# A change to a kernel

A Trainium2 kernel in raw Bass. Each change is traced through the code before it is run; then its result is given, and at the end why.

## The inputs

From the reference program:

~~~python
kernel_name = 'mk_gnn_ffn_d2_gnn_r32_44c3b0'
~~~

The reference program's inputs, by name, type and shape:

~~~text
x: float32 [3125, 256]
src: int32 [53125]
dst: int32 [53125]
edge_attr_64: float32 [53125, 64]
L0_gnn_Wq: float32 [256, 256]
L0_gnn_Wk: float32 [256, 256]
L0_gnn_Wv: float32 [256, 256]
L0_gnn_We: float32 [64, 8]
L0_gnn_Wo: float32 [256, 256]
L0_gnn_bo: float32 [256]
L0_ffn_W1: float32 [256, 1024]
L0_ffn_b1: float32 [1024]
L0_ffn_Wg: float32 [1024, 8]
L0_ffn_bg: float32 [8]
L0_ffn_Wd: float32 [8, 1024, 256]
L0_ffn_bd: float32 [8, 256]
L1_gnn_W1: float32 [256, 256]
L1_gnn_W2: float32 [256, 256]
L1_gnn_b: float32 [256]
L1_ffn_Wr: float32 [256, 8]
L1_ffn_br: float32 [8]
L1_ffn_ln_g: float32 [8, 256]
L1_ffn_ln_b: float32 [8, 256]
L1_ffn_W1: float32 [8, 256, 1024]
L1_ffn_b1: float32 [8, 1024]
L1_ffn_W2: float32 [8, 1024, 256]
L1_ffn_b2: float32 [8, 256]
~~~

## The kernel

This version passes the check below. Parts that the changes do not touch are left out, as marked.

~~~python
from contextlib import ExitStack
import concourse.bass as bass
from concourse import mybir
F32 = mybir.dt.float32
BF16 = mybir.dt.bfloat16
I32 = mybir.dt.int32
ALU = mybir.AluOpType
ACT = mybir.ActivationFunctionType
AX = mybir.AxisListType
N_NODES, D = 3125, 256
N_EDGES, ED = 53125, 64
H, DH = 8, 32
X, C = 8, 1024
P = 125
T = N_NODES // P
G = 5
NG = T // G
J = N_EDGES // P
EITER = J // (G * G)
KD, KC = D // 128, C // 128
S = 128
NB0 = (N_NODES + X * (S - 1)) // S
NB1 = (2 * N_NODES + X * (S - 1)) // S
# ... lines 24 to 29 left out
class Order:
    def __init__(self, sem):
        self.sem, self.n, self.base = sem, 0, 0
    def link(self, eng, ins):
        ins.then_inc(self.sem, 1)
        self.n += 1
        eng.wait_ge(self.sem, self.base + self.n)
    def turn(self, i, per):
        self.base, self.start, self.per = i * per, self.n, per
    def leave(self, turns):
        assert self.n - self.start == self.per, (self.n - self.start, self.per)
        self.base, self.n = 0, self.start + turns * self.per
def build(nc, x, src, dst, edge_attr_64, L0_gnn_Wq, L0_gnn_Wk, L0_gnn_Wv, L0_gnn_We, L0_gnn_Wo, L0_gnn_bo,
          L0_ffn_W1, L0_ffn_b1, L0_ffn_Wg, L0_ffn_bg, L0_ffn_Wd, L0_ffn_bd, L1_gnn_W1, L1_gnn_W2, L1_gnn_b,
          L1_ffn_Wr, L1_ffn_br, L1_ffn_ln_g, L1_ffn_ln_b, L1_ffn_W1, L1_ffn_b1, L1_ffn_W2, L1_ffn_b2, out):
    top = ExitStack()
    def sb(ctx, name, shape, dt=F32):
        return ctx.enter_context(nc.sbuf_tensor(name, shape, dt))
    def ps(ctx, name, shape, dt=F32):
        return ctx.enter_context(nc.psum_tensor(name, shape, dt))
    def sem(name):
        return top.enter_context(nc.semaphore(name))
    def dram(name, shape, dt=F32):
        return nc.dram_tensor(name, shape, dt, kind="Internal").ap()
    def rows_of_tiles(a):
        return a.rearrange("(t p) d -> p t d", p=P)
    with top:
        q_rows = dram("q_rows", [N_NODES, D])
        k_rows = dram("k_rows", [N_NODES, D])
# ... lines 59 to 67 stand in the diff
        ident = sb(top, "ident", [128, 128])
        iota_row = sb(top, "iota_row", [P, P])
        before = sb(top, "before", [P, P])
        ones = sb(top, "ones", [128, 128])
# ... lines 72 to 76 left out
        carry_on = sb(top, "carry_on", [P, T, P])
        counts = sb(top, "counts", [P, 2, T])
        has_in = sb(top, "has_in", [P, T])
# ... lines 80 to 88 stand in the diff
        rstd = sb(top, "rstd", [P, G])
        root_t = sb(top, "root_t", [P, T])
        tile_n = sb(top, "tile_n", [P, G, D])
        exp_par = sb(top, "exp_par", [128, X, KC + 2 * KD])
        b1_0 = sb(top, "b1_0", [128, KC])
        dve_order = Order(sem("dve_order"))
        act_order = Order(sem("act_order"))
        pool_order = Order(sem("pool_order"))
        carrier = sem("carrier")
# ... lines 98 to 105 left out
        def normalise(v, src_tile, dst_tile):
            v.sem_inc(carrier, 1)
            for u in range(G):
                last = nc.vector.bn_stats(stats[:, u, :], src_tile(u))
            dve_order.link(v, last)
            v.sem_inc(carrier, 1)
            for u in range(G):
                last = nc.vector.bn_aggr(mean_var[:, u, :], stats[:, u, :])
            dve_order.link(v, last)
            dve_order.link(v, nc.vector.tensor_scalar(variance[:], mean_var[:, :, 1], LN_EPS, None, ALU.add))
            inverse_root(v, rstd[:], variance[:], root_t[:, 0:G])
            for u in range(G):
                last = nc.vector.tensor_scalar(dst_tile(u), src_tile(u), mean_var[:, u, 0:1], rstd[:, u:u + 1],
                                               ALU.subtract, ALU.mult)
            return last
        def turn_tiles(pe, psum, tiles):
            for n in range(G * KD):
                u, k = n // KD, n % KD
                last = nc.tensor.transpose(psum[:, n // 4, (n % 4) * P:(n % 4 + 1) * P],
                                           tiles[:, u, k * 128:(k + 1) * 128], ident[0:P, 0:P])
            return last
        def fetch_turned(tT, psum):
            for b in range(3):
                n = min(4, G * KD - 4 * b)
                last = nc.scalar.activation(tT[:, 4 * b:4 * b + n, :].rearrange("p n c -> p (n c)"),
                                            psum[:, b, 0:n * P], ACT.Copy)
            return last
        s_x, s_edges, s_w0, s_par, s_zero, s_fill = (sem(n) for n in ("x_loaded", "edges_loaded", "qkv_w_loaded", "par_loaded",
                                                     "zeros_made", "slots_filled"))
# ... lines 135 to 137 left out
        with ExitStack() as st:
# ... lines 139 to 142 left out
            par = sb(st, "par", [X * KC, 4, 128])
# ... lines 144 to 151 left out
            def _(sp):
# ... lines 153 to 157 left out
                with sp.Fori(0, NG) as i:
                    sp.wait_ge(s_qk0e, (i + 1) * G + G)
                    for n, rows in enumerate((q_rows, k_rows)):
                        sp.dma_start(rows_of_tiles(rows)[:, bass.ds(i * G, G), :],
                                     qk[:, bass.ds(i * G, G), n * D:(n + 1) * D]).then_inc(s_qst, 16)
                sp.wait_ge(s_qst, 32 * NG)
                sp.wait_ge(s_edges, 32)
            @block.gpsimd
            def _(pool):
                nc.gpsimd.memset(zeros[:], 0.0).then_inc(s_zero, 1)
                nc.gpsimd.memset(ones[:], 1.0).then_inc(s_const, 1)
                pool_order.link(pool, nc.gpsimd.memset(ident[:], 0.0))
                nc.gpsimd.affine_select(out=ident[:], in_=ident[:], compare_op=ALU.not_equal, fill=1.0, base=0,
                                        pattern=[[-1, 128]], channel_multiplier=1).then_inc(s_const, 1)
                pool_order.link(pool, nc.gpsimd.memset(before[:], 1.0))
                nc.gpsimd.affine_select(out=before[:], in_=before[:], compare_op=ALU.is_gt, fill=0.0, base=0,
                                        pattern=[[1, P]], channel_multiplier=-1).then_inc(s_const, 1)
# ... lines 175 to 180 left out
            @block.scalar
            def _(act):
                for n, (a, r) in enumerate(((L1_ffn_b1, "e (c f) -> (e c) f"), (L1_ffn_ln_g, "e (c f) -> (e c) f"),
# ... lines 184 to 190 stand in the diff
                        act.dma_start(flat[:, at:at + n], zeros[:, 0:n]).then_inc(s_fill, 16)
                act.sem_inc(s_qk0e, G)
                with act.Fori(0, NG) as i:
                    act.wait_ge(s_tr0, i + 1)
                    fetch_turned(tT, psT).then_inc(s_t0, 1)
                    for u in range(G):
                        act.wait_ge(s_qk0, i * G + u + 1)
                        act.sem_inc(carrier, 1)
                        nc.scalar.activation(qk[:, bass.ds(i * G + u, 1), 0:D].rearrange("p a d -> p (a d)"),
# ... lines 200 to 206 stand in the diff
                pe.wait_ge(s_par, 64)
                for n in range(4):
                    last = nc.tensor.transpose(psP[:, par_at[n]:par_at[n] + par_rows[n]], par[0:par_rows[n], n, :],
# ... lines 210 to 212 left out
                with pe.Fori(0, NG) as i:
                    pe.wait_ge(s_n0, i + 1)
                    turn_tiles(pe, psT, tile_n).then_inc(s_tr0, 1)
# ... lines 216 to 382 left out
        with ExitStack() as st:
# ... lines 384 to 448 left out
            def _(v):
# ... lines 450 to 515 left out
                link(nc.vector.tensor_tensor(den[:], den[:], has_in[:].unsqueeze(2).to_broadcast([P, T, H]), ALU.mult))
                link(nc.vector.tensor_tensor(den[:], den[:], psO[0:P, 0:T * H].rearrange("p (t h) -> p t h", h=H), ALU.add))
# ... lines 518 to 533 stand in the diff
            psT = ps(st, "psT3", [128, 3, 512])
            psO = ps(st, "psO3", [128, 3 * 512])
            psH = ps(st, "psH3", [128, 2, 512])
            psG = psO[0:P, G * D:G * D + G * X]
            block = st.enter_context(nc.Block())
            @block.sync
            def _(sp):
                sp.dma_start(wo[:], L0_gnn_Wo.rearrange("(k p) d -> p k d", p=128)).then_inc(s_w3, 16)
# ... lines 542 to 603 stand in the diff
                            pe.wait_ge(s_ge3, i * 2 * KC + n - 1)
                        for k in range(KD):
                            last = nc.tensor.matmul(psH[:, n % 2, 0:HALF[f]], w1[:, k, m * 128:(m + 1) * 128],
                                                    nT[:, k, f * HALF[0]:f * HALF[0] + HALF[f]],
                                                    start=(k == 0), stop=(k == KD - 1))
                        last.then_inc(s_h3, 1)
                    pe.wait_ge(s_ge3, (i + 1) * 2 * KC)
                    for u in range(G):
                        for m in range(KC):
# ... lines 613 to 619 stand in the diff
            with ExitStack() as st:
                e3 = sb(st, name + "e3", [P, T, X])
# ... lines 622 to 624 left out
                both = sb(st, name + "both", [P, T, X])
# ... lines 626 to 628 left out
                one_row = sb(st, name + "ones", [P, T])
                step = sb(st, name + "step", [P, X, T])
# ... lines 631 to 638 stand in the diff
                @block.gpsimd
# ... lines 640 to 646 stand in the diff
                        for t in range(T):
                            nc.gpsimd.indirect_dma_start(out=xg, out_offset=bass.IndirectOffsetOnAxis(
                                ap=slot_i[:, k, t:t + 1], axis=0), in_=n_sb[:, t, :], in_offset=None).then_inc(s_scat, 16)
# ... lines 650 to 660 left out
                @block.vector
                def _(v):
# ... lines 663 to 668 stand in the diff
                    link(nc.vector.tensor_reduce(col[:, 0, :], prob[:], AX.X, ALU.add))
                    link(nc.vector.reciprocal(col[:, 0, :], col[:, 0, :]))
                    link(nc.vector.tensor_tensor(prob[:], prob[:], over_e(0), ALU.mult))
# ... lines 672 to 701 left out
                    for k in range(picks):
                        link(nc.vector.tensor_tensor(work[:], run[:], pick[:, k], ALU.mult))
                        link(nc.vector.tensor_reduce(slot_f[:, k, :], work[:], AX.X, ALU.add))
# ... lines 705 to 726 stand in the diff
                yr = [sb(st, f"{name}yr_{n}", [S, D]) for n in range(2)]
                par = [sb(st, f"{name}par_{n}", [128, KC + 2 * KD]) for n in range(2)]
                psT = ps(st, name + "psT", [128, 2, 512])
                psH = [ps(st, f"{name}psH{n}", [128, C]) for n in range(2)]
                psY = ps(st, name + "psY", [128, 2, 512])
                exp_flat = exp_par[:].rearrange("p e c -> p (e c)")
                npar = KC + 2 * KD
                block = st.enter_context(nc.Block())
# ... lines 735 to 834 stand in the diff
        with ExitStack() as st:
            yt = sb(st, "yt6", [P, T, D])
# ... lines 837 to 869 left out
        with ExitStack() as st:
# ... lines 871 to 891 left out
            def _(v):
# ... lines 893 to 895 left out
                with v.Fori(0, EITER) as i:
                    dve_order.turn(i, G * (G - 1))
                    for g in range(G):
# ... lines 899 to 911 left out
                        ins.then_inc(s_acc, 1)
                        v.wait_ge(s_acc, i * G + g + 2)
                        v.sem_inc(s_free7, 1)
                dve_order.leave(EITER)
            @block.sync
            def _(sp):
                sp.sem_inc(s_accfree, G)
                to = run_rows.rearrange("(p j) d -> p j d", p=P)
                with sp.Fori(0, EITER) as i:
                    for g in range(G):
                        sp.wait_ge(s_acc, i * G + g + 2)
                        for a, b in HALVES:
# ... lines 924 to 940 stand in the diff
            carry_stage = sb(st, "carry_stage", [P, G, P])
            tS = sb(st, "tS8", [128, G * KD, P])
            tQ = sb(st, "tQ8", [128, G * KD, P])
            psT = ps(st, "psT8", [128, 3, 512])
            psO = ps(st, "psO8", [128, 3 * 512])
            psG = ps(st, "psG8", [128, 512])
            block = st.enter_context(nc.Block())
            @block.sync
            def _(sp):
                sp.dma_start(wg1[:], L1_gnn_W1.rearrange("(k p) d -> p k d", p=128)).then_inc(s_w8, 16)
# ... lines 951 to 959 stand in the diff
                    nc.gpsimd.indirect_dma_start(out=gr[:, t, :], out_offset=None, in_=run_rows,
                                                 in_offset=bass.IndirectOffsetOnAxis(ap=end_i[:, t:t + 1], axis=0))\
# ... lines 962 to 1038 stand in the diff
        s_y1, s_o11, s_out = [sem(f"y1_{n}_gathered") for n in range(2)], sem("o11_ready"), sem("out_stored")
        with ExitStack() as st:
            yt = sb(st, "yt11", [P, 2, T, D])
# ... lines 1042 to 1085 left out
~~~

## The check

Each version is built for the chip and then run in the instruction-level simulator with its race detector on. The run must end, and the outputs must be finite and agree with the reference within bounds. A version can fail by a data race, a semaphore race, a deadlock, NaN or inf, wrong values, a read of memory that it has not written, or a refusal by the build. The simulator fills memory that was never written with NaN and refuses most reads of bytes that still belong to an earlier tile. The race detector takes semaphore waits and drains, with what follows from them, as order. Queue order serves between TensorE's matmuls and transposes, except in the row-tile case below; on another engine it does not order a compute instruction's write after an earlier compute instruction's read, whatever the distance. It also counts as data races, when nothing orders them, two engines on one PSUM bank and 32-partition quadrant, reads included; two matmuls from different row tiles of one tiling mode into one bank and quadrant; and two Pool instructions in which different Q7 cores both read or both write the same 16 partitions, the cores being counted from each operand's start partition. A wait on an engine's compute instruction covers its earlier compute instructions. Most reads of SBUF or PSUM bytes last written under another tensor's name are refused, padding included.

## Change 1, to the kernel above

~~~diff
--- before.py
+++ after.py
@@ -59,9 +59,9 @@
         expsum_rows = dram("expsum_rows", [N_EDGES, H])
         f_rows = dram("f_rows", [N_NODES, D])
         run_rows = dram("run_rows", [N_EDGES, D])
-        xg0 = dram("xg0", [(NB0 + 1) * S, D])
+        xg0 = dram("xg0", [NB0 * S, D])
         yg0 = dram("yg0", [NB0 * S, D])
-        xg1 = dram("xg1", [(NB1 + 1) * S, D])
+        xg1 = dram("xg1", [NB1 * S, D])
         yg1 = dram("yg1", [NB1 * S, D])
         x_sb = sb(top, "x_sb", [P, T, D])
         n_sb = sb(top, "n_sb", [P, T, D])
@@ -80,9 +80,10 @@
         rsq_deg = sb(top, "rsq_deg", [P, T])
         end_i = sb(top, "end_i", [P, T], I32)
         logits = sb(top, "logits", [P, T, X])
+        gate_b = sb(top, "gate_b", [P, X])
         gate = sb(top, "gate", [P, 2, T])
         slot_i = sb(top, "slot_i", [P, 2, T], I32)
-        block_e = sb(top, "block_e", [1, NB1 + 2], I32)
+        block_e = sb(top, "block_e", [1, NB1], I32)
         stats = sb(top, "stats", [P, G, 6])
         mean_var = sb(top, "mean_var", [P, G, 2])
         variance = sb(top, "variance", [P, G])
@@ -184,7 +185,7 @@
                                             (L1_ffn_ln_b, "e (c f) -> (e c) f"), (L0_ffn_b1, "(c f) -> c f"))):
                     act.dma_start(par[0:par_rows[n], n, :], a.rearrange(r, f=128)).then_inc(s_par, 16)
                 act.wait_ge(s_zero, 1)
-                for xg, nb in ((xg0, NB0 + 1), (xg1, NB1 + 1)):
+                for xg, nb in ((xg0, NB0), (xg1, NB1)):
                     flat = xg.rearrange("(p r) d -> p (r d)", p=128)
                     for at in range(0, nb * D, 2048):
                         n = min(2048, nb * D - at)
@@ -200,7 +201,7 @@
                                              psQ[0:P, u % 2, 0:D], ACT.Copy, scale=DH ** -0.5)
                         nc.scalar.activation(qk[:, bass.ds(i * G + u, 1), D:2 * D].rearrange("p a d -> p (a d)"),
                                              psQ[0:P, u % 2, D:2 * D], ACT.Copy).then_inc(s_qk0e, 1)
-                act.wait_ge(s_fill, 16 * ((NB0 * D + D + 2047) // 2048 + (NB1 * D + D + 2047) // 2048))
+                act.wait_ge(s_fill, 16 * (-(-NB0 * D // 2048) - (-NB1 * D // 2048)))
             @block.tensor
             def _(pe):
                 pe.wait_ge(s_const, 6)
@@ -518,16 +519,16 @@
                 link(nc.vector.tensor_scalar(den2[:], den[:], 1e-30, None, ALU.max))
                 link(nc.vector.reciprocal(den2[:], den2[:]))
                 link(nc.vector.tensor_tensor(attn[:], den[:], den2[:], ALU.mult))
-        s_w3, s_agg, s_tr3, s_t3, s_o3, s_n3, s_h3, s_ge3, s_lg3, s_lg3e = (sem(n) for n in (
-            "w3_loaded", "agg_ready", "tr3_done", "t3_ready", "o3_done", "n3_ready", "h3_done", "gelu3_done", "logits3_done",
-            "logits3_kept"))
+        s_w3, s_agg, s_trA, s_tA, s_trB, s_tB, s_o3, s_n3, s_kept3, s_h3, s_ge3, s_lg3, s_lg3e = (sem(n) for n in (
+            "w3_loaded", "agg_ready", "agg_turned", "aggT_ready", "n3_turned", "n3T_ready", "o3_done", "n3_ready", "n3_kept",
+            "h3_done", "gelu3_done", "logits3_done", "logits3_kept"))
         HALF = (313, 312)
         with ExitStack() as st:
             wo = sb(st, "wo", [128, KD, D])
             bo = sb(st, "bo", [1, D])
             w1 = sb(st, "w1_3", [128, KD, C])
             wg = sb(st, "wg", [128, KC, X])
-            bg = sb(st, "bg", [P, X])
+            tile_a = sb(st, "tile_a", [P, G, D])
             tT = sb(st, "tT3", [128, G * KD, P])
             nT = sb(st, "nT3", [128, KD, G * P])
             hT = sb(st, "hT3", [128, KC, G * P])
@@ -542,62 +543,85 @@
                 sp.dma_start(bo[:], L0_gnn_bo.rearrange("(a d) -> a d", a=1)).then_inc(s_w3, 16)
                 sp.dma_start(w1[:], L0_ffn_W1.rearrange("(k p) d -> p k d", p=128)).then_inc(s_w3, 16)
                 sp.dma_start(wg[:], L0_ffn_Wg.rearrange("(k p) d -> p k d", p=128)).then_inc(s_w3, 16)
-                sp.dma_start(bg[:], L0_ffn_bg.partition_broadcast(P)).then_inc(s_w3, 16)
+                sp.dma_start(gate_b[:], L0_ffn_bg.partition_broadcast(P)).then_inc(s_w3, 16)
                 sp.wait_ge(s_w3, 80)
             @block.vector
             def _(v):
-                v.wait_ge(s_w3, 80)
-                with v.Fori(0, NG) as i:
-                    dve_order.turn(i, 17)
+                def weigh(i):
                     tiles = bass.ds(i * G, G)
-                    nc.vector.tensor_tensor(tile_n[:].rearrange("p u (h d) -> p (u h) d", h=H),
+                    nc.vector.tensor_tensor(tile_a[:].rearrange("p u (h d) -> p (u h) d", h=H),
                                             n_sb[:, tiles, :].rearrange("p u (h d) -> p (u h) d", h=H),
                                             attn[:, tiles, :].rearrange("p u h -> p (u h)").unsqueeze(2)
                                             .to_broadcast([P, G * H, DH]), ALU.mult).then_inc(s_agg, 1)
+                def update(i):
+                    tiles = bass.ds(i * G, G)
                     v.wait_ge(s_o3, i + 1)
                     dve_order.link(v, nc.vector.tensor_tensor(x_sb[:, tiles, :], x_sb[:, tiles, :],
-                                                              psO[0:P, 0:G * D].rearrange("p (u d) -> p u d", d=D), ALU.add))
+                                                              psO[0:P, :].rearrange("p (u d) -> p u d", d=D)[:, 0:G, :], ALU.add))
+                    v.wait_ge(s_trB, i + 1)
                     dve_order.link(v, normalise(v, lambda u: x_sb[:, bass.ds(i * G + u, 1), :].rearrange("p a d -> p (a d)"),
                                                 lambda u: tile_n[:, u, :]))
                     v.sem_inc(s_n3, 1)
-                    dve_order.link(v, nc.vector.tensor_tensor(n_sb[:, tiles, :], tile_n[:], tile_n[:], ALU.max))
-                    v.wait_ge(s_lg3, i + 1)
-                    nc.vector.tensor_tensor(logits[:, tiles, :], psG.rearrange("p (u e) -> p u e", e=X),
-                                            bg[:].unsqueeze(1).to_broadcast([P, G, X]), ALU.add).then_inc(s_lg3e, 1)
-                dve_order.leave(NG)
+                    nc.vector.tensor_tensor(n_sb[:, tiles, :], tile_n[:], tile_n[:], ALU.max).then_inc(s_kept3, 1)
+                v.sem_inc(s_n3, 1)
+                weigh(0)
+                update_links = 16
+                update(0)
+                weigh(1)
+                with v.Fori(1, NG - 1) as i:
+                    dve_order.turn(i - 1, update_links)
+                    update(i)
+                    weigh(i + 1)
+                dve_order.leave(NG - 2)
+                update(NG - 1)
+                v.wait_ge(s_kept3, NG)
             @block.scalar
             def _(act):
-                with act.Fori(0, NG) as i:
-                    act.wait_ge(s_tr3, i * 2 + 1)
-                    fetch_turned(tT, psT).then_inc(s_t3, 1)
-                    act.wait_ge(s_tr3, i * 2 + 2)
+                def fetch_aggregate(i):
+                    act.wait_ge(s_trA, i + 1)
+                    fetch_turned(tT, psT).then_inc(s_tA, 1)
+                def gelus(i):
+                    act.wait_ge(s_trB, i + 2)
                     for u in range(G):
                         for k in range(KD):
                             n = u * KD + k
                             last = nc.scalar.activation(nT[:, k, u * P:(u + 1) * P],
                                                         psT[:, n // 4, (n % 4) * P:(n % 4 + 1) * P], ACT.Copy)
-                    last.then_inc(s_t3, 1)
+                    last.then_inc(s_tB, 1)
                     for n in range(2 * KC):
                         m, f = n // 2, n % 2
                         act.wait_ge(s_h3, i * 2 * KC + n + 1)
                         nc.scalar.activation(hT[:, m, f * HALF[0]:f * HALF[0] + HALF[f]], psH[:, n % 2, 0:HALF[f]], ACT.Gelu,
                                              bias=b1_0[:, m:m + 1]).then_inc(s_ge3, 1)
+                def keep_logits(i):
+                    act.wait_ge(s_lg3, i + 1)
+                    act.sem_inc(carrier, 1)
+                    nc.scalar.activation(logits[:, bass.ds(i * G, G), :].rearrange("p u e -> p (u e)"), psG, ACT.Copy)\
+                      .then_inc(s_lg3e, 1)
+                fetch_aggregate(0)
+                with act.Fori(0, NG - 1) as i:
+                    fetch_aggregate(i + 1)
+                    gelus(i)
+                    keep_logits(i)
+                gelus(NG - 1)
+                keep_logits(NG - 1)
             @block.tensor
             def _(pe):
-                pe.wait_ge(s_w3, 80)
-                with pe.Fori(0, NG) as i:
+                def project(i):
                     pe.wait_ge(s_agg, i + 1)
-                    turn_tiles(pe, psT, tile_n).then_inc(s_tr3, 1)
-                    pe.wait_ge(s_t3, i * 2 + 1)
+                    turn_tiles(pe, psT, tile_a).then_inc(s_trA, 1)
+                    pe.wait_ge(s_tA, i + 1)
+                    pe.wait_ge(s_n3, i + 1)
                     for u in range(G):
                         nc.tensor.matmul(psO[0:P, u * D:(u + 1) * D], ones[0:1, 0:P], bo[:], start=True, stop=False)
                         for k in range(KD):
                             last = nc.tensor.matmul(psO[0:P, u * D:(u + 1) * D], tT[:, u * KD + k, :], wo[:, k, :],
                                                     start=False, stop=(k == KD - 1))
                     last.then_inc(s_o3, 1)
-                    pe.wait_ge(s_n3, i + 1)
-                    turn_tiles(pe, psT, tile_n).then_inc(s_tr3, 1)
-                    pe.wait_ge(s_t3, i * 2 + 2)
+                def gate_logits(i):
+                    pe.wait_ge(s_n3, i + 2)
+                    turn_tiles(pe, psT, tile_n).then_inc(s_trB, 1)
+                    pe.wait_ge(s_tB, i + 1)
                     for n in range(2 * KC):
                         m, f = n // 2, n % 2
                         if n >= 2:
@@ -613,7 +637,13 @@
                             last = nc.tensor.matmul(psG[:, u * X:(u + 1) * X], hT[:, m, u * P:(u + 1) * P], wg[:, m, :],
                                                     start=(m == 0), stop=(m == KC - 1))
                     last.then_inc(s_lg3, 1)
-                    pe.wait_ge(s_lg3e, i + 1)
+                pe.sem_inc(s_trB, 1)
+                pe.wait_ge(s_w3, 80)
+                project(0)
+                with pe.Fori(0, NG - 1) as i:
+                    project(i + 1)
+                    gate_logits(i)
+                gate_logits(NG - 1)
         def route(name, picks, n_blocks, xg):
             s_pick, s_cum, s_slot, s_block, s_scat = (sem(name + n) for n in (
                 "_picked", "_counted", "_slots", "_blocks", "_scattered"))
@@ -631,8 +661,8 @@
                 full = sb(st, name + "full", [P, X, T])
                 nblk = sb(st, name + "nblk", [P, 3, X])
                 slot_f = sb(st, name + "slot_f", [P, 2, T])
-                b_of = sb(st, name + "b_of", [1, n_blocks + 1, X])
-                be_f = sb(st, name + "be_f", [1, n_blocks + 1])
+                b_of = sb(st, name + "b_of", [1, n_blocks, X])
+                be_f = sb(st, name + "be_f", [1, n_blocks])
                 psN = ps(st, name + "psN", [128, 512])
                 block = st.enter_context(nc.Block())
                 s_iota = sem(name + "_iota")
@@ -640,7 +670,7 @@
                 def _(pool):
                     nc.gpsimd.iota(step[:], pattern=[[0, X], [S, T]], base=0, channel_multiplier=0,
                                    allow_small_or_imprecise_dtypes=True).then_inc(s_iota, 1)
-                    nc.gpsimd.iota(b_of[:], pattern=[[1, n_blocks + 1], [0, X]], base=0, channel_multiplier=0,
+                    nc.gpsimd.iota(b_of[:], pattern=[[1, n_blocks], [0, X]], base=0, channel_multiplier=0,
                                    allow_small_or_imprecise_dtypes=True).then_inc(s_iota, 1)
                     pool.wait_ge(s_slot, 1)
                     for k in range(picks):
@@ -663,6 +693,7 @@
                     link = lambda ins: dve_order.link(v, ins)
                     over_e = lambda c: col[:, c, :].unsqueeze(2).to_broadcast([P, T, X])
                     link(nc.vector.memset(one_row[:], 1.0))
+                    link(nc.vector.tensor_tensor(logits[:], logits[:], gate_b[:].unsqueeze(1).to_broadcast([P, T, X]), ALU.add))
                     link(nc.vector.tensor_reduce(col[:, 0, :], logits[:], AX.X, ALU.max))
                     nc.vector.tensor_tensor(work[:], logits[:], over_e(0), ALU.subtract).then_inc(s_pick, 1)
                     v.wait_ge(s_pick, 2)
@@ -705,22 +736,22 @@
                         last = nc.vector.tensor_copy(slot_i[:, k, :], slot_f[:, k, :])
                     last.then_inc(s_slot, 1)
                     link(nc.vector.tensor_tensor(b_of[:], b_of[:], nblk[0:1, 1, :].unsqueeze(1)
-                                                 .to_broadcast([1, n_blocks + 1, X]), ALU.is_ge))
+                                                 .to_broadcast([1, n_blocks, X]), ALU.is_ge))
                     link(nc.vector.tensor_reduce(be_f[:], b_of[:], AX.X, ALU.add))
                     link(nc.vector.tensor_scalar(be_f[:], be_f[:], float(X - 1), None, ALU.min))
-                    link(nc.vector.tensor_copy(block_e[:, 0:n_blocks + 1], be_f[:]))
+                    link(nc.vector.tensor_copy(block_e[:, 0:n_blocks], be_f[:]))
         def experts(name, n_blocks, xg, yg, W1, W2, b2, own_w1):
-            s_w1, s_x0 = sem(name + "_common_w1"), [sem(f"{name}_rows{n}") for n in range(2)]
-            s_w = [sem(f"{name}_weights{n}") for n in range(2)]
+            s_w1c, s_x0 = sem(name + "_common_w1"), [sem(f"{name}_rows{n}") for n in range(2)]
+            s_w1 = [sem(f"{name}_w1_{n}_loaded") for n in range(2)] if own_w1 else None
+            s_w2 = [sem(f"{name}_w2_{n}_loaded") for n in range(2)]
             s_tr, s_xT, s_h, s_ge, s_y, s_ye, s_yfree, s_yst = (sem(name + n) for n in (
                 "_turned", "_xT_ready", "_hidden", "_gelu", "_y_done", "_y_ready", "_y_free", "_y_stored"))
-            per_w = 16 * (3 if own_w1 else 2)
             turns = n_blocks // 2
             assert n_blocks == 2 * turns
             with ExitStack() as st:
                 w1 = [sb(st, f"{name}w1_{n}", [128, KD, C]) for n in range(2 if own_w1 else 1)]
                 w2 = [sb(st, f"{name}w2_{n}", [128, KC, D]) for n in range(2)]
-                b2r = [sb(st, f"{name}b2_{n}", [1, D]) for n in range(2)]
+                b2r = [sb(st, f"{name}b2_{n}", [S, D]) for n in range(2)]
                 xr = [sb(st, f"{name}xr_{n}", [S, D]) for n in range(2)]
                 xT = [sb(st, f"{name}xT_{n}", [128, KD, S]) for n in range(2)]
                 hT = [sb(st, f"{name}hT_{n}", [128, KC, S]) for n in range(2)]
@@ -735,100 +766,123 @@
                 @block.sync
                 def _(sp):
                     if not own_w1:
-                        sp.dma_start(w1[0][:], W1.rearrange("(k p) c -> p k c", p=128)).then_inc(s_w1, 16)
-                    sp.dma_start(xr[0][:], xg[0:S, :]).then_inc(s_x0[0], 16)
-                    with sp.Fori(0, turns) as i:
+                        sp.dma_start(w1[0][:], W1.rearrange("(k p) c -> p k c", p=128)).then_inc(s_w1c, 16)
+                    with sp.Fori(0, turns) as t:
                         for s in range(2):
-                            e = sp.value_load(block_e[0:1, bass.ds(i * 2 + s, 1)], min_val=0, max_val=X - 1)
-                            sp.wait_ge(s_y, i * 2 + s + 1)
+                            b = t * 2 + s
+                            e = sp.value_load(block_e[0:1, bass.ds(b, 1)], min_val=0, max_val=X - 1)
+                            sp.wait_ge(s_tr, b + 1)
+                            sp.dma_start(xr[s][:], xg[bass.ds(b * S, S), :]).then_inc(s_x0[s], 16)
                             if own_w1:
+                                sp.wait_ge(s_h, b * 2 + 2)
                                 sp.dma_start(w1[s][:], W1[bass.ds(e, 1)].rearrange("a (k p) c -> p (a k) c", p=128))\
-                                  .then_inc(s_w[s], 16)
-                            sp.dma_start(w2[s][:], W2[bass.ds(e, 1)].rearrange("a (k p) c -> p (a k) c", p=128)).then_inc(s_w[s], 16)
-                            sp.dma_start(b2r[s][:], b2[bass.ds(e, 1), :]).then_inc(s_w[s], 16)
-                            sp.wait_ge(s_tr, i * 2 + s + 1)
-                            sp.dma_start(xr[1 - s][:], xg[bass.ds((i * 2 + s + 1) * S, S), :]).then_inc(s_x0[1 - s], 16)
+                                  .then_inc(s_w1[s], 16)
+                            sp.wait_ge(s_ye, b + 1)
+                            sp.dma_start(w2[s][:], W2[bass.ds(e, 1)].rearrange("a (k p) c -> p (a k) c", p=128)).then_inc(s_w2[s], 16)
+                            sp.dma_start(b2r[s][:], b2[bass.ds(e, 1), :].to_broadcast([S, D])).then_inc(s_w2[s], 16)
                 @block.gpsimd
                 def _(pool):
                     pool.sem_inc(s_yfree, 2)
-                    with pool.Fori(0, turns) as i:
+                    with pool.Fori(0, turns) as t:
                         for s in range(2):
-                            pool.wait_ge(s_ye, i * 2 + s + 1 + 2)
+                            pool.wait_ge(s_ye, t * 2 + s + 1 + 2)
                             pool.sem_inc(carrier, 1)
-                            pool.dma_start(yg[bass.ds((i * 2 + s) * S, S), :], yr[s][:]).then_inc(s_yst, 16)
-                            pool.wait_ge(s_yst, (i * 2 + s + 1) * 16)
+                            pool.dma_start(yg[bass.ds((t * 2 + s) * S, S), :], yr[s][:]).then_inc(s_yst, 16)
+                            pool.wait_ge(s_yst, (t * 2 + s + 1) * 16)
                             pool.sem_inc(s_yfree, 1)
                 @block.scalar
                 def _(act):
                     act.sem_inc(s_ge, 2)
-                    with act.Fori(0, turns) as i:
+                    with act.Fori(0, turns) as t:
                         for s in range(2):
                             for m in range(KC):
                                 if m % (KC // 2) == 0:
-                                    act.wait_ge(s_h, (i * 2 + s) * 2 + 1 + m // (KC // 2))
+                                    act.wait_ge(s_h, (t * 2 + s) * 2 + 5 + m // (KC // 2))
                                 last = nc.scalar.activation(hT[s][:, m, :], psH[s][:, m * 128:(m + 1) * 128], ACT.Gelu,
                                                             bias=par[s][:, m:m + 1] if own_w1 else b1_0[:, m:m + 1])
                             last.then_inc(s_ge, 1)
-                def turn_block(n):
-                    for k in range(KD):
-                        last = nc.tensor.transpose(psT[:, n, k * 128:(k + 1) * 128], xr[n][:, k * 128:(k + 1) * 128], ident[:])
-                    last.then_inc(s_tr, 1)
                 @block.tensor
                 def _(pe):
-                    pe.sem_inc(s_y, 2)
-                    pe.sem_inc(s_tr, 1)
-                    pe.wait_ge(s_x0[0], 16)
-                    turn_block(0)
+                    def turn(t, s):
+                        pe.wait_ge(s_x0[s], (t + 1) * 16)
+                        for k in range(KD):
+                            last = nc.tensor.transpose(psT[:, s, k * 128:(k + 1) * 128], xr[s][:, k * 128:(k + 1) * 128], ident[:])
+                        last.then_inc(s_tr, 1)
+                    def hidden(t, s):
+                        b = t * 2 + s
+                        pe.wait_ge(s_xT, b + 1)
+                        if own_w1:
+                            pe.wait_ge(s_w1[s], (t + 1) * 16)
+                        pe.wait_ge(s_ge, b + 1)
+                        for m in range(KC):
+                            for k in range(KD):
+                                last = nc.tensor.matmul(psH[s][:, m * 128:(m + 1) * 128],
+                                                        w1[s if own_w1 else 0][:, k, m * 128:(m + 1) * 128], xT[s][:, k, :],
+                                                        start=(k == 0), stop=(k == KD - 1))
+                            if m % (KC // 2) == KC // 2 - 1:
+                                last.then_inc(s_h, 1)
+                    def output(t, s):
+                        b = t * 2 + s
+                        pe.wait_ge(s_w2[s], (t + 1) * 32)
+                        pe.wait_ge(s_ge, b + 3)
+                        pe.wait_ge(s_ye, b + 1)
+                        for m in range(KC):
+                            last = nc.tensor.matmul(psY[:, s, 0:D], hT[s][:, m, :], w2[s][:, m, :],
+                                                    start=(m == 0), stop=(m == KC - 1))
+                        last.then_inc(s_y, 1)
+                    pe.sem_inc(s_tr, 2)
+                    pe.sem_inc(s_h, 4)
+                    turn(0, 0)
+                    turn(0, 1)
                     if not own_w1:
-                        pe.wait_ge(s_w1, 16)
-                    with pe.Fori(0, turns) as i:
-                        for s in range(2):
-                            pe.wait_ge(s_xT, i * 2 + s + 1)
-                            pe.wait_ge(s_w[s], (i + 1) * per_w)
-                            pe.wait_ge(s_ge, i * 2 + s + 1)
-                            for m in range(KC):
-                                for k in range(KD):
-                                    last = nc.tensor.matmul(psH[s][:, m * 128:(m + 1) * 128],
-                                                            w1[s if own_w1 else 0][:, k, m * 128:(m + 1) * 128], xT[s][:, k, :],
-                                                            start=(k == 0), stop=(k == KD - 1))
-                                if m % (KC // 2) == KC // 2 - 1:
-                                    last.then_inc(s_h, 1)
-                            pe.wait_ge(s_x0[1 - s], (i + 1 + s) * 16)
-                            turn_block(1 - s)
-                            pe.wait_ge(s_ge, i * 2 + s + 3)
-                            pe.wait_ge(s_ye, i * 2 + s + 1)
-                            nc.tensor.matmul(psY[:, s, 0:D], ones[0:1, 0:S], b2r[s][:], start=True, stop=False)
-                            for m in range(KC):
-                                last = nc.tensor.matmul(psY[:, s, 0:D], hT[s][:, m, :], w2[s][:, m, :],
-                                                        start=False, stop=(m == KC - 1))
-                            last.then_inc(s_y, 1)
+                        pe.wait_ge(s_w1c, 16)
+                    hidden(0, 0)
+                    with pe.Fori(0, turns - 1) as t:
+                        hidden(t, 1)
+                        turn(t + 1, 0)
+                        output(t, 0)
+                        hidden(t + 1, 0)
+                        turn(t + 1, 1)
+                        output(t, 1)
+                    hidden(turns - 1, 1)
+                    output(turns - 1, 0)
+                    output(turns - 1, 1)
                 @block.vector
                 def _(v):
-                    def fetch_rows(n, order, turned):
+                    def fetch_rows(t, s, order):
+                        b = t * 2 + s
                         if own_w1:
                             e = v.value_load(block_e[0:1, order], min_val=0, max_val=X - 1)
-                            dve_order.link(v, nc.vector.tensor_copy(par[n][:], exp_flat[:, bass.ds(e * npar, npar)]))
-                        v.wait_ge(s_tr, turned)
+                            v.wait_ge(s_ge, b + 1)
+                            v.sem_inc(carrier, 1)
+                            dve_order.link(v, nc.vector.tensor_copy(par[s][:], exp_flat[:, bass.ds(e * npar, npar)]))
+                        v.wait_ge(s_tr, b + 3)
                         if own_w1:
                             for k in range(KD):
-                                last = nc.vector.tensor_scalar(xT[n][:, k, :], psT[:, n, k * 128:(k + 1) * 128],
-                                                               par[n][:, KC + k:KC + k + 1],
-                                                               par[n][:, KC + KD + k:KC + KD + k + 1], ALU.mult, ALU.add)
+                                last = nc.vector.tensor_scalar(xT[s][:, k, :], psT[:, s, k * 128:(k + 1) * 128],
+                                                               par[s][:, KC + k:KC + k + 1],
+                                                               par[s][:, KC + KD + k:KC + KD + k + 1], ALU.mult, ALU.add)
                         else:
-                            last = nc.vector.tensor_copy(xT[n][:].rearrange("p k c -> p (k c)"), psT[:, n, 0:KD * 128])
+                            last = nc.vector.tensor_copy(xT[s][:].rearrange("p k c -> p (k c)"), psT[:, s, 0:KD * 128])
                         last.then_inc(s_xT, 1)
+                    def fetch_output(t, s):
+                        b = t * 2 + s
+                        v.wait_ge(s_y, b + 1)
+                        v.wait_ge(s_yfree, b + 1)
+                        nc.vector.tensor_tensor(yr[s][:], psY[:, s, 0:D], b2r[s][:], ALU.add).then_inc(s_ye, 1)
                     v.sem_inc(s_ye, 2)
-                    fetch_rows(0, slice(0, 1), 2)
-                    with v.Fori(0, turns) as i:
+                    for s in range(2):
+                        fetch_rows(0, s, slice(s, s + 1))
+                    with v.Fori(0, turns - 1) as t:
                         if own_w1:
-                            dve_order.turn(i, 2)
+                            dve_order.turn(t, 2)
                         for s in range(2):
-                            fetch_rows(1 - s, bass.ds(i * 2 + s + 1, 1), i * 2 + s + 3)
-                            v.wait_ge(s_y, i * 2 + s + 3)
-                            v.wait_ge(s_yfree, i * 2 + s + 1)
-                            nc.vector.tensor_copy(yr[s][:], psY[:, s, 0:D]).then_inc(s_ye, 1)
+                            fetch_rows(t + 1, s, bass.ds(t * 2 + s + 2, 1))
+                            fetch_output(t, s)
                     if own_w1:
-                        dve_order.leave(turns)
+                        dve_order.leave(turns - 1)
+                    for s in range(2):
+                        fetch_output(turns - 1, s)
         route("r0", 1, NB0, xg0)
         experts("m0", NB0, xg0, yg0, L0_ffn_W1, L0_ffn_Wd, L0_ffn_bd, False)
         s_y0, s_f6, s_f6st = sem("y0_gathered"), sem("f6_ready"), sem("f6_stored")
@@ -924,17 +978,20 @@
                             sp.dma_start(to[a:b, bass.ds(i * G * G + g * G, G), :], acc[a:b, g]).then_inc(s_accst, 16)
                         sp.wait_ge(s_accst, (i * G + g + 1) * 32)
                         sp.sem_inc(s_accfree, 1)
-        s_w8, s_b8, s_gr, s_bd, s_g8, s_tr8, s_t8, s_e8, s_n8, s_lg8, s_lg8e, s_cs = (sem(n) for n in (
-            "w8_loaded", "bias8_loaded", "sums8_gathered", "joined8", "g8_ready", "tr8_done", "t8_ready", "e8_done", "n8_ready",
-            "logits8_done", "logits8_kept", "carry_staged"))
+        s_w8, s_b8, s_gr, s_bd, s_g8, s_tr8, s_t8, s_e8, s_ef, s_n8, s_tr8n, s_t8n, s_lg8, s_lg8e, s_cs = (sem(n) for n in (
+            "w8_loaded", "bias8_loaded", "sums8_gathered", "joined8", "g8_ready", "sums8_turned", "sums8T_ready", "e8_done",
+            "e8_fetched", "n8_ready", "n8_turned", "n8T_ready", "logits8_done", "logits8_kept", "carry_staged"))
+        s_br = sem("router_bias_loaded")
         with ExitStack() as st:
             wg1 = sb(st, "wg1", [128, KD, D])
             wg2 = sb(st, "wg2", [128, KD, D])
             wr = sb(st, "wr", [128, KD, X])
             bn = sb(st, "bn", [P, D])
-            br = sb(st, "br", [P, X])
             gr = sb(st, "gr", [P, T, D])
+            tile_s = sb(st, "tile_s", [P, G, D])
             tile_q = sb(st, "tile_q", [P, G, D])
+            squares = sb(st, "squares", [P, G, D])
+            tN = sb(st, "tN8", [128, G * KD, P])
             emb = sb(st, "emb", [P, G, D])
             sq = sb(st, "sq", [P, G])
             inv_norm = sb(st, "inv_norm", [P, G])
@@ -951,9 +1008,10 @@
                 sp.dma_start(wg2[:], L1_gnn_W2.rearrange("(k p) d -> p k d", p=128)).then_inc(s_w8, 16)
                 sp.dma_start(wr[:], L1_ffn_Wr.rearrange("(k p) d -> p k d", p=128)).then_inc(s_w8, 16)
                 sp.dma_start(bn[:], L1_gnn_b.partition_broadcast(P)).then_inc(s_b8, 16)
-                sp.dma_start(br[:], L1_ffn_br.partition_broadcast(P)).then_inc(s_b8, 16)
+                sp.dma_start(gate_b[:], L1_ffn_br.partition_broadcast(P)).then_inc(s_br, 16)
                 sp.wait_ge(s_w8, 48)
-                sp.wait_ge(s_b8, 32)
+                sp.wait_ge(s_b8, 16)
+                sp.wait_ge(s_br, 16)
             @block.gpsimd
             def _(pool):
                 for t in range(T):
@@ -962,77 +1020,112 @@
                       .then_inc(s_gr, 16)
             @block.vector
             def _(v):
-                v.wait_ge(s_gr, 16 * T)
-                v.wait_ge(s_b8, 32)
-                with v.Fori(0, NG) as i:
-                    dve_order.turn(i, 50)
-                    link = lambda ins: dve_order.link(v, ins)
+                link = lambda ins: dve_order.link(v, ins)
+                one = lambda a, i, u: a[:, bass.ds(i * G + u, 1), :].rearrange("p a d -> p (a d)")
+                def stage_carry(i):
                     tiles = bass.ds(i * G, G)
-                    one = lambda a, u: a[:, bass.ds(i * G + u, 1), :].rearrange("p a d -> p (a d)")
                     nc.vector.tensor_tensor(carry_stage[:], carry_on[:, tiles, :], carry_on[:, tiles, :], ALU.max).then_inc(s_cs, 1)
+                def join(i):
+                    tiles = bass.ds(i * G, G)
                     v.wait_ge(s_bd, i + 1)
                     for u in range(G):
-                        last = nc.vector.scalar_tensor_tensor(one(gr, u), one(gr, u), has_in[:, bass.ds(i * G + u, 1)],
+                        last = nc.vector.scalar_tensor_tensor(one(gr, i, u), one(gr, i, u), has_in[:, bass.ds(i * G + u, 1)],
                                                               psO[0:P, u * D:(u + 1) * D], ALU.mult, ALU.add)
                     link(last)
                     link(nc.vector.tensor_tensor(gr[:, tiles, :], gr[:, tiles, :],
                                                  rsq_deg[:, tiles].unsqueeze(2).to_broadcast([P, G, D]), ALU.mult))
-                    nc.vector.tensor_tensor(tile_n[:], n_sb[:, tiles, :], gr[:, tiles, :], ALU.add)
+                    nc.vector.tensor_tensor(tile_s[:], n_sb[:, tiles, :], gr[:, tiles, :], ALU.add)
                     nc.vector.tensor_tensor(tile_q[:], n_sb[:, tiles, :], gr[:, tiles, :], ALU.mult).then_inc(s_g8, 1)
+                def fetch_embedding(i):
                     v.wait_ge(s_e8, i + 1)
                     for u in range(G):
                         last = nc.vector.scalar_tensor_tensor(emb[:, u, :], psO[0:P, u * D:(u + 1) * D],
                                                               has_in[:, bass.ds(i * G + u, 1)], bn[:], ALU.mult, ALU.add)
                     link(last)
+                    v.sem_inc(s_ef, 1)
+                def finish(i):
+                    tiles = bass.ds(i * G, G)
                     link(nc.vector.scalar_tensor_tensor(emb[:], emb[:], 0.01, emb[:], ALU.mult, ALU.max))
-                    link(nc.vector.tensor_tensor(tile_q[:], emb[:], emb[:], ALU.mult))
-                    link(nc.vector.tensor_reduce(sq[:], tile_q[:], AX.X, ALU.add))
+                    link(nc.vector.tensor_tensor(squares[:], emb[:], emb[:], ALU.mult))
+                    link(nc.vector.tensor_reduce(sq[:], squares[:], AX.X, ALU.add))
                     link(nc.vector.tensor_scalar(sq[:], sq[:], 1e-24, None, ALU.max))
                     inverse_root(v, inv_norm[:], sq[:], root_t[:, 0:G])
                     link(nc.vector.tensor_tensor(emb[:], emb[:], inv_norm[:].unsqueeze(2).to_broadcast([P, G, D]), ALU.mult))
                     link(nc.vector.tensor_tensor(x_sb[:, tiles, :], x_sb[:, tiles, :], emb[:], ALU.add))
-                    link(normalise(v, lambda u: one(x_sb, u), lambda u: tile_n[:, u, :]))
+                    link(normalise(v, lambda u: one(x_sb, i, u), lambda u: tile_n[:, u, :]))
                     v.sem_inc(s_n8, 1)
-                    link(normalise(v, lambda u: tile_n[:, u, :], lambda u: one(n_sb, u)))
-                    v.wait_ge(s_lg8, i + 1)
-                    nc.vector.tensor_tensor(logits[:, tiles, :], psG[0:P, 0:G * X].rearrange("p (u e) -> p u e", e=X),
-                                            br[:].unsqueeze(1).to_broadcast([P, G, X]), ALU.add).then_inc(s_lg8e, 1)
-                dve_order.leave(NG)
+                    link(normalise(v, lambda u: tile_n[:, u, :], lambda u: one(n_sb, i, u)))
+                v.wait_ge(s_gr, 16 * T)
+                v.wait_ge(s_b8, 16)
+                v.sem_inc(s_ef, 1)
+                stage_carry(0)
+                join(0)
+                with v.Fori(0, NG - 1) as i:
+                    dve_order.turn(i, 50)
+                    stage_carry(i + 1)
+                    fetch_embedding(i)
+                    join(i + 1)
+                    v.wait_ge(s_tr8n, i + 1)
+                    finish(i)
+                dve_order.leave(NG - 1)
+                fetch_embedding(NG - 1)
+                v.wait_ge(s_tr8n, NG)
+                finish(NG - 1)
             @block.scalar
             def _(act):
-                with act.Fori(0, NG) as i:
-                    for n, to in enumerate((tS, tQ, tS)):
-                        act.wait_ge(s_tr8, i * 3 + n + 1)
+                def fetch_sums(i):
+                    for n, to in enumerate((tS, tQ)):
+                        act.wait_ge(s_tr8, i * 2 + n + 1)
                         fetch_turned(to, psT).then_inc(s_t8, 1)
+                def keep_logits(i):
+                    act.wait_ge(s_tr8n, i + 2)
+                    fetch_turned(tN, psT).then_inc(s_t8n, 1)
+                    act.wait_ge(s_lg8, i + 1)
+                    act.sem_inc(carrier, 1)
+                    nc.scalar.activation(logits[:, bass.ds(i * G, G), :].rearrange("p u e -> p (u e)"), psG[0:P, 0:G * X], ACT.Copy)\
+                      .then_inc(s_lg8e, 1)
+                fetch_sums(0)
+                with act.Fori(0, NG - 1) as i:
+                    fetch_sums(i + 1)
+                    keep_logits(i)
+                keep_logits(NG - 1)
+                act.wait_ge(s_lg8e, NG)
             @block.tensor
             def _(pe):
-                pe.wait_ge(s_w8, 48)
-                with pe.Fori(0, NG) as i:
+                def products(i):
                     pe.wait_ge(s_cs, i + 1)
+                    pe.wait_ge(s_ef, i + 1)
                     for u in range(G):
                         last = nc.tensor.matmul(psO[0:P, u * D:(u + 1) * D],
                                                 carry_stage[:, u, :], acc[:, G - 1, G - 1, :], start=True, stop=True)
                     last.then_inc(s_bd, 1)
                     pe.wait_ge(s_g8, i + 1)
-                    turn_tiles(pe, psT, tile_n).then_inc(s_tr8, 1)
-                    pe.wait_ge(s_t8, i * 3 + 1)
+                    turn_tiles(pe, psT, tile_s).then_inc(s_tr8, 1)
+                    pe.wait_ge(s_t8, i * 2 + 1)
                     turn_tiles(pe, psT, tile_q).then_inc(s_tr8, 1)
-                    pe.wait_ge(s_t8, i * 3 + 2)
+                    pe.wait_ge(s_t8, i * 2 + 2)
                     for u in range(G):
                         for n, (tt, w) in enumerate(((tS, wg1), (tQ, wg2))):
                             for k in range(KD):
                                 last = nc.tensor.matmul(psO[0:P, u * D:(u + 1) * D], tt[:, u * KD + k, :], w[:, k, :],
                                                         start=(n == 0 and k == 0), stop=(n == 1 and k == KD - 1))
                     last.then_inc(s_e8, 1)
+                def route_logits(i):
                     pe.wait_ge(s_n8, i + 1)
-                    turn_tiles(pe, psT, tile_n).then_inc(s_tr8, 1)
-                    pe.wait_ge(s_t8, i * 3 + 3)
+                    turn_tiles(pe, psT, tile_n).then_inc(s_tr8n, 1)
+                    pe.wait_ge(s_t8n, i + 1)
                     for u in range(G):
                         for k in range(KD):
-                            last = nc.tensor.matmul(psG[0:P, u * X:(u + 1) * X], tS[:, u * KD + k, :], wr[:, k, :],
+                            last = nc.tensor.matmul(psG[0:P, u * X:(u + 1) * X], tN[:, u * KD + k, :], wr[:, k, :],
                                                     start=(k == 0), stop=(k == KD - 1))
                     last.then_inc(s_lg8, 1)
-                    pe.wait_ge(s_lg8e, i + 1)
+                pe.sem_inc(s_tr8n, 1)
+                pe.wait_ge(s_w8, 48)
+                products(0)
+                with pe.Fori(0, NG - 1) as i:
+                    products(i + 1)
+                    route_logits(i)
+                route_logits(NG - 1)
         acc_ctx.close()
         route("r1", 2, NB1, xg1)
         experts("m1", NB1, xg1, yg1, L1_ffn_W1, L1_ffn_W2, L1_ffn_b2, True)
~~~

### Trace

1. Hunks in order.
- xg0, xg1 and block_e shrink by one block; gate_b becomes a top-level tensor. The fill loop and its wait follow.
- Attention output/gating phase: DVE, ACT and PE are pipelined. New tile_a, s_trA/s_tA, s_trB/s_tB, s_kept3. psO, psT and psG are reused, and logits are now copied by ACT.
- route: the bias gate_b is added there; b_of and be_f shrink.
- experts: new semaphores s_w1 and s_w2, with s_w1c in place of the old s_w1, b2r widened to [S, D], and separate turn, hidden, output, fetch_rows and fetch_output.
- Phase 8: tile_s, squares, tN, s_ef, s_tr8n and s_t8n; the same style of pipelining, with psG as its own tensor.

2. Sizes. NB0 = (3125+1016)//128 = 32 and NB1 = 7266//128 = 56. The fills are 32*256/2048 = 4 and 56*256/2048 = 7 DMAs, so the new wait is 16*11, which matches. Both counts are even, so `n_blocks == 2 * turns` holds. The last block read is b = 31 or 55, inside the arrays.

3. DVE counts in phase 3. update has links for the psO add, for normalise's internals and for its end. The old body of 17 also linked the n_sb copy, and now that copy increments s_kept3 instead, so 16 is right. `Fori(1, NG - 1)` makes 3 trips and `leave(NG - 2)` also has 3. s_kept3 ends at 5 = NG.

4. Is tile_a overwritten while PE turns it? weigh(1) follows update(0), whose `v.wait_ge(s_o3, i + 1)` at 1 comes after PE's turn of tile_a. Closed. For tile_n, update(1) waits s_trB >= 2, which is the initial 1 plus gate_logits(0)'s turn. Closed.

5. psT in phase 3. PE runs project(0), project(1), gate(0), project(2), gate(1), and so on. project(1) waits s_tA >= 2 after its turn, so gate(0) may overwrite psT. gate(0) waits s_tB >= 1 before project(2) turns. ACT's order fetch(0), fetch(1), gelus(0), keep(0), fetch(2) matches, so no cycle appears.

6. psO and psG. psO is [128, 3 * 512] float32, three banks of 512 columns. Its 5*256 = 1280 product columns end inside the third bank (columns 1024 to 1535). The unchanged line `psG = psO[0:P, G * D:G * D + G * X]` puts psG at columns 1280 to 1319, the same third bank and the same partitions. Which accesses to that bank may meet?
- DVE: `psO[0:P, :]...[:, 0:G, :]` in update, whose u = 4 slice is columns 1024 to 1279.
- PE: project's matmuls for u = 4, and gate_logits' matmuls into psG.
- ACT: keep_logits reads psG.

7. PE project against DVE: project(1) waits `s_n3, i + 1` = 2, which is the initial 1 plus update(0). That closes. PE project(2) against ACT keep_logits(0): project(2) waits s_tA >= 3, and ACT posts it in fetch_aggregate(2), after keep_logits(0). That closes too, a wait on ACT covering its earlier instructions.

8. DVE update(1) against PE gate_logits(0). DVE starts its psO read once s_o3 >= 2, posted by project(1). PE then runs gate_logits(0) at once: `pe.wait_ge(s_n3, i + 2)` asks for 2, which update(0) has already posted; `pe.wait_ge(s_tB, i + 1)` asks for 1, from ACT's gelus(0); the s_ge3 waits also come from ACT. Does any of these depend on update(1)? gelus(0) waits s_trB >= 2 and s_h3, both from PE. fetch_aggregate(1) depends on s_agg = 2, from weigh(1), which DVE issues before update(1). None reaches the psO read in update(1). Only update(1)'s later sem_inc would make s_n3 = 3, and gate_logits(0) does not ask for it.

9. Is it ordered in the other direction? update(1) waits s_trB >= 2 only after the psO add, and that increment precedes the psG matmuls anyway. The psO add waits only on s_o3. So PE's write of psG (third bank, quadrants 0 to 3) and DVE's read of psO (the same bank and quadrants) have no order. The columns are disjoint, but the Trainium skill's PSUM page says a different address in the same bank and quadrant still collides.

10. Middle trip i = 2: project(3) posts s_o3 = 4, and update(3) reads while gate_logits(2), needing only s_n3 >= 4 from update(2), goes on to psG. The same gap exists. At the end, update(4) reads after s_o3 = 5 while gate_logits(3) writes psG. ACT's keep_logits(i), gated by s_lg3, is equally unordered against update(i+1): two engines reading one bank. In the old body this was closed, because update's s_n3 of the same trip came before the psG matmuls and the s_lg3e wait came before the next project.

11. Experts, b = 2t + s. xr: s_tr >= b+1 with initial 2 means block b-2 was turned. w1: s_h >= 2b+2 with initial 4 means hidden(b-2) is done. w2 and b2r: s_ye >= b+1 means fetch_output(b-2) is done. par: s_ge >= b+1 means gelu(b-2) is done. hidden(b) follows output(b-2) on PE, protecting hT through s_h. turn(b+2) needs only output(b-1) for SP to move on, so there is no cycle. psT and psY use bank s; the halves do not share a bank.

12. Phase 8. products(i+1) waits s_ef >= i+2, posted after fetch_embedding(i), so psO is free. psG here is `psG8`, its own bank, so step 6's sharing does not recur. psT alternation is held by s_t8 and s_t8n. finish(i) waits s_tr8n >= i+1, which covers tile_n. stage_carry(i+1) follows join(i)'s s_bd wait. The three PSUM tensors total seven banks.

13. Weighing. The expert and phase 8 rewrites hold in the traced counts. The fault is in phase 3: psG still lives in psO's third bank while the pipelining lets update(i+1) run beside gate_logits(i) and keep_logits(i). Values would likely stay right since the columns differ, but the detector goes by semaphore order and counts bank sharing between engines. The forecast is a data race in the form of a PSUM bank conflict.

Verdict before the run: it fails with a data race (chance of passing: 7 in 100).

### Result

The version failed with a data race.

~~~text
PsumBankConflict: PSUM bank conflict (core 0): PE WRITE(psO3) and the earlier DVE READ(psO3) both use PSUM bank 5, partitions 0-31, and nothing orders them: the earlier instruction is DVE instruction #901 and engine PE is only synchronized with DVE instructions through #900.
Prior Instruction I-1622 : DVE TensorTensor out=[dt.float32@x_sb_set:R[DVE_tmp_1629][[6400, 125], [1, 1280]]] in=[dt.float32@x_sb_set:R[DVE_tmp_1629][[6400, 125], [1, 1280]], dt.float32@psO3_set:[[1536, 125], [1, 1280]]] op=AluOpType.add  update:S[dve_order]++1
Current Instruction I-2138 :  PE Matmult wait:S[gelu3_done]>=R[PE_tmp_2135] out=[dt.float32@psO3_set+1280:[[1536, 125], [1, 8]]] in=[dt.float32@wg_set:[[64, 128], [1, 8]], dt.float32@hT3_set:[[5000, 128], [1, 125]]] start_tensor_calc=True stop_tensor_calc=False tile_size=(128, 128) tile_position=(0, 0) 
~~~

## Trying a fix

Step 8 found this race. DVE #901, I-1622, is the `psO3` add of `update(i+1)`; PE I-2138 is `gate_logits(i)`'s first matmul into `psG`, at column 1280, in bank 5. Its printed wait, `gelu3_done`, does not follow that add, so PE is synchronized only through #900.

~~~diff
--- before.py
+++ after.py
@@ -575,4 +575,5 @@
                 dve_order.leave(NG - 2)
                 update(NG - 1)
+                v.sem_inc(s_n3, 1)
                 v.wait_ge(s_kept3, NG)
             @block.scalar
@@ -632,4 +633,5 @@
                                                     start=(k == 0), stop=(k == KD - 1))
                         last.then_inc(s_h3, 1)
+                    pe.wait_ge(s_n3, i + 3)
                     pe.wait_ge(s_ge3, (i + 1) * 2 * KC)
                     for u in range(G):
~~~

`s_n3 >= i + 3` puts the `psG` matmuls after `update(i+1)`, and `s_lg3` carries that order to `keep_logits(i)`. `update(i+1)` needs only `project(i+1)` and this gate's earlier turn, so no cycle forms. The last gate asks for NG + 2: one initial increment, NG updates and the added one. The main risk left is a second fault in the rewritten expert or router phases, hidden so far; their printed waits recount correctly. Chance of passing: 86 in 100.

The patched version passed the check.

The run confirms that the PE wait clears the reported conflict and that the wait counts hold; the patched version was not run on a chip. The patch cures the fault but adds more order than needed: `s_n3` also waits for `normalise`, so the overlap of `update(i + 1)`'s normalisation with the logit matmuls is given up. An increment on a semaphore of its own right after the `psO` add would likely do; that was not tried.

## Why change 1 failed

The Trainium skill's PSUM page gives the rule that decides it: two engines may not use one bank and quadrant unordered, reads included, even on disjoint columns. On a chip such a pair may raise `PSUM_COLLISION` and return wrong reads. Before the change, `pe.wait_ge(s_n3, i + 1)` put each trip's psO add before its psG matmuls, and `pe.wait_ge(s_lg3e, i + 1)` held back the next trip.

The trace in hindsight. Steps 6 and 8 decided it, and the message names the pair they found.

Step 1 is false: "xg0, xg1 and block_e shrink by one block". `block_e` goes from `NB1 + 2` to `NB1`, two entries.

Step 13 is false for a chip: "Values would likely stay right since the columns differ". The skill's PSUM page measured mostly wrong data for colliding readers, disjoint columns included.

Step 10's second pair, ACT `keep_logits(i)` against `update(i+1)`, follows from the code but is not in the message. In the patched version the DVE read comes before the psG matmuls, and the `s_lg3` wait before `keep_logits(i)` carries that order to ACT. The pass also supports steps 11 and 12, whose lines the patched version keeps.

To carry over. When a loop is pipelined so that accesses of different trips may overlap, list the PSUM tensors by bank and quadrant, views cut from a tensor's spare columns included. Check that any two accesses by different engines to one bank and quadrant, reads included, are ordered.
